# A change to a kernel

A Trainium2 kernel in Tile. Each change is traced through the code before it is run; then its result is given, and at the end why.

## The inputs

From the reference program:

~~~python
kernel_name = 'mk_xattn_ffn_d2_seqx_r4_9ff374'
~~~

The reference program's inputs, by name, type and shape:

~~~text
x: float32 [2, 512, 1024]
ctx_4096: float32 [2, 1024, 1024]
mask_BxSxS2_ff0: float32 [2, 512, 1024]
L0_xattn_x1_scale: float32 [1]
L0_xattn_x1_zp: float32 [1]
L0_xattn_x2_scale: float32 [1]
L0_xattn_x2_zp: float32 [1]
L0_ffn_W: float32 [1024, 1024]
L0_ffn_b: float32 [1024]
L0_ffn_A: float32 [8, 16, 1024]
L0_ffn_B: float32 [8, 1024, 16]
L0_ffn_router_W: float32 [8, 1024]
L0_ffn_router_b: float32 [8]
L1_xattn_wq: float32 [1024, 4096]
L1_xattn_wk: float32 [1024, 1024]
L1_xattn_wv: float32 [1024, 1024]
L1_xattn_wo: float32 [4096, 1024]
L1_ffn_W_up: float32 [1024, 1024]
L1_ffn_gate_w: float32 [4, 1024]
L1_ffn_expert_bias: float32 [4]
L1_ffn_lora_A: float32 [4, 8, 1024]
L1_ffn_lora_B: float32 [4, 1024, 8]
~~~

## The kernel

This version passes the check below.

~~~python
from contextlib import ExitStack
from itertools import chain
import numpy as np
import concourse.bass as bass
import concourse.tile as tile
from concourse import mybir
from concourse._compat import with_exitstack
from concourse.bass import ts
from concourse.masks import make_identity
F32 = mybir.dt.float32
BF16 = mybir.dt.bfloat16
AF = mybir.ActivationFunctionType
ALU = mybir.AluOpType
AX = mybir.AxisListType
P = 128
B, S, D = 2, 512, 1024
S2 = 1024
NH, NKV, DH = 32, 8, 128
GRP = NH // NKV
E0, R0 = 8, 16
E1, R1 = 4, 8
Q_START, Q_END = 179, S - 1
LORA_SCALING = 2.0
EPS = 1e-5
QMAX = 255.0
RND = 12582912.0
QMID = 128.0
NT = S // P
NC = D // P
NKT = S2 // P
HALF = 512
ATT_SCALE = float(np.float32(1.0) / np.sqrt(np.float32(DH)))
@with_exitstack
def decoder_kernel(
    ctx: ExitStack,
    tc: tile.TileContext,
    x_in: bass.AP,
    ctx_in: bass.AP,
    ctxT_in: bass.AP,
    maskT_in: bass.AP,
    qparams: dict,
    w0T: bass.AP,
    b0: bass.AP,
    a0T: bass.AP,
    bl0T: bass.AP,
    r0T: bass.AP,
    rb0: bass.AP,
    wq: bass.AP,
    wk: bass.AP,
    wv: bass.AP,
    wo: bass.AP,
    wupT: bass.AP,
    gaT: bass.AP,
    ebias: bass.AP,
    bl1T: bass.AP,
    cos_in: bass.AP,
    sin_in: bass.AP,
    out: bass.AP,
):
    nc = tc.nc
    const = ctx.enter_context(tc.tile_pool(name="const", bufs=1))
    sb = ctx.enter_context(tc.tile_pool(name="sb", bufs=1))
    ps = ctx.enter_context(tc.tile_pool(name="ps", bufs=2, space=bass.MemoryType.PSUM))
    dr = ctx.enter_context(tc.tile_pool(name="dr", bufs=1, space=bass.MemoryType.DRAM))
    n_tiles = [0]
    def new(shape, tag, bufs, dtype=F32):
        n_tiles[0] += 1
        return sb.tile(list(shape), dtype, tag=tag, name=f"{tag}_{n_tiles[0]}", bufs=bufs)
    def u8(shape, dtype=F32):
        return new(shape, "u8", 14, dtype)
    def u4(shape, dtype=F32):
        return new(shape, "u4", 17, dtype)
    def u2(shape, dtype=F32):
        return new(shape, "u2", 10, dtype)
    def small(shape):
        return new(shape, "small", 16)
    def ps_wide():
        n_tiles[0] += 1
        return ps.tile([P, D], F32, tag="wide", name=f"wide_{n_tiles[0]}", bufs=2)
    def ps_b(shape=(P, HALF), dtype=F32):
        n_tiles[0] += 1
        return ps.tile(list(shape), dtype, tag="b", name=f"b_{n_tiles[0]}", bufs=4)
    def ps_tr():
        return ps_b((P, 4, P))
    def spill(shape, name):
        return dr.tile(list(shape), F32, tag=name, name=name, bufs=1)
    ident = const.tile([P, P], F32, name="ident")
    make_identity(nc, ident)
    eps_t = const.tile([P, 1], F32, name="eps_t")
    nc.gpsimd.memset(eps_t, EPS)
    prefer = const.tile([P, E1], F32, name="prefer")
    for e in range(E1):
        nc.gpsimd.memset(prefer[:, e : e + 1], float(E1 - e))
    sel = const.tile([P, E0], F32, name="sel")
    nc.vector.tensor_reduce(sel, ident.rearrange("p (e r) -> p e r", r=R0), AX.X, ALU.add)
    qp = {}
    for name, ap in qparams.items():
        t = const.tile([P, 1], F32, name=f"qp_{name}")
        nc.gpsimd.dma_start(t, ap.partition_broadcast(P))
        qp[name] = t
    for side in ("x1", "x2"):
        t = const.tile([P, 1], F32, name=f"qp_inv_{side}")
        nc.vector.reciprocal(t, qp[f"{side}_scale"])
        qp[f"{side}_inv"] = t
    c_x1 = const.tile([P, 1], F32, name="c_x1")
    c_x2 = const.tile([P, 1], F32, name="c_x2")
    for c_t, side in ((c_x1, "x1"), (c_x2, "x2")):
        nc.vector.tensor_scalar(c_t, qp[f"{side}_zp"], -1.0, QMID, ALU.mult, ALU.add)
    kc2 = const.tile([P, 1], F32, name="kc2")
    nc.vector.tensor_scalar_mul(kc2, c_x2, float(D))
    s12 = const.tile([P, 1], F32, name="s12")
    nc.vector.tensor_tensor(s12, qp["x1_scale"], qp["x2_scale"], ALU.mult)
    ident_b = const.tile([P, P], BF16, name="ident_b")
    nc.vector.tensor_copy(ident_b, ident)
    ones_b = const.tile([P, P], BF16, name="ones_b")
    nc.vector.memset(ones_b, 1.0)
    rb_t = const.tile([P, E0], F32, name="rb_t")
    nc.gpsimd.dma_start(rb_t, rb0.partition_broadcast(P))
    eb_t = const.tile([P, E1], F32, name="eb_t")
    nc.gpsimd.dma_start(eb_t, ebias.partition_broadcast(P))
    r0_t = const.tile([P, NC, E0], F32, name="r0_t")
    nc.gpsimd.dma_start(r0_t, r0T.rearrange("(c p) e -> p c e", p=P))
    NGA = E1 + E1 * R1
    ga_t = const.tile([P, NC, NGA], F32, name="ga_t")
    nc.gpsimd.dma_start(ga_t, gaT.rearrange("(c p) e -> p c e", p=P))
    cos_t = [const.tile([P, HALF], F32, name="cos_t"), None]
    sin_t = [const.tile([P, HALF], F32, name="sin_t"), None]
    evac = [0]
    def copy_out(dst, src):
        evac[0] += 1
        if evac[0] % 2:
            nc.scalar.copy(dst, src)
        else:
            nc.vector.tensor_copy(dst, src)
    def moments(x_t, mv):
        stats = small([P, 2, 6])
        for i in range(2):
            nc.vector.bn_stats(stats[:, i, :], x_t[:, ts(i, HALF)])
        nc.vector.bn_aggr(mv, stats)
    def scaled(x_t, mean, rstd):
        h = u4([P, D])
        nc.vector.tensor_scalar(h, x_t, mean, rstd, ALU.subtract, ALU.mult)
        return h
    def layernorm(x_t):
        mv = small([P, 2])
        moments(x_t, mv)
        rstd = small([P, 1])
        nc.scalar.activation(rstd, mv[:, 1:2], AF.Sqrt, bias=eps_t)
        nc.vector.reciprocal(rstd, rstd)
        return scaled(x_t, mv[:, 0:1], rstd)
    def all_moments(b):
        mv, ready = small([P, NT, 2]), []
        for t in range(NT):
            moments(rows(b, t), mv[:, t, :])
            yield ready
        rstd = small([P, NT])
        nc.scalar.activation(rstd, mv[:, :, 1], AF.Sqrt, bias=eps_t)
        yield ready
        nc.vector.reciprocal(rstd, rstd)
        ready += [(mv[:, t, 0:1], rstd[:, t : t + 1]) for t in range(NT)]
        yield ready
    def quantized(dst, src, side):
        nc.vector.tensor_scalar(
            src, src, qp[f"{side}_inv"], qp[f"{side}_zp"], ALU.mult, ALU.add
        )
        nc.vector.tensor_scalar(src, src, 0.0, QMAX, ALU.max, ALU.min)
        nc.vector.tensor_scalar(dst, src, RND, RND + QMID, ALU.add, ALU.subtract)
    def transposed(src, dsts):
        tr = ps_wide().rearrange("p (i n) -> p i n", n=P)
        for i in range(NC):
            nc.tensor.transpose(tr[:, i, :], src[:, ts(i, P)], ident)
        nc.scalar.copy(dsts[0], tr[:, 0:4, :])
        nc.vector.tensor_copy(dsts[1], tr[:, 4:8, :])
    def rope(dst, acc, half, scale):
        for _ in rope_steps(dst, acc, half, scale):
            pass
    def rope_steps(dst, acc, half, scale):
        rot = u2([P, HALF])
        nc.scalar.activation(rot[0:64, :], acc[64:128, :], AF.Copy, scale=scale)
        nc.scalar.activation(rot[64:128, :], acc[0:64, :], AF.Copy, scale=scale)
        yield
        nc.vector.scalar_tensor_tensor(
            dst, acc, scale, cos_t[half], ALU.mult, ALU.mult
        )
        nc.vector.tensor_tensor(rot, rot, sin_t[half], ALU.mult)
        nc.vector.tensor_tensor(dst, dst, rot, ALU.add)
    def left_sums(eng, *args):
        return last_of(left_steps(eng, *args))
    def right_sums(eng, *args):
        return last_of(right_steps(eng, *args))
    def last_of(steps):
        for result in steps:
            pass
        return result
    def left_steps(eng, a11, a12, a21, a22, fresh):
        s1 = fresh()
        eng.tensor_tensor(s1, a21, a22, ALU.add)
        yield
        s2 = fresh()
        eng.tensor_tensor(s2, s1, a11, ALU.subtract)
        yield
        eng.tensor_tensor(a21, a11, a21, ALU.subtract)
        yield
        s4 = fresh()
        eng.tensor_tensor(s4, a12, s2, ALU.subtract)
        yield [a11, a12, s4, a22, s1, s2, a21]
    def right_steps(eng, b11, b12, b21, b22, fresh):
        t1 = fresh()
        eng.tensor_tensor(t1, b12, b11, ALU.subtract)
        yield
        t2 = fresh()
        eng.tensor_tensor(t2, b22, t1, ALU.subtract)
        yield
        eng.tensor_tensor(b12, b22, b12, ALU.subtract)
        yield
        t4 = fresh()
        eng.tensor_tensor(t4, b21, t2, ALU.subtract)
        yield [b11, b21, b22, t4, t1, t2, b12]
    def seven(product, emit):
        banks = {}
        for i in (1, 2, 6, 7, 5, 4, 3):
            first = {2: 1, 4: 7, 3: 5}.get(i, i)
            if i == first:
                banks[i] = ps_b()
            acc = banks[first]
            product(i, acc, i == first)
            if i == 1:
                u, c22, c21 = u2([P, HALF]), None, None
                nc.scalar.copy(u, acc)
            elif i == 2:
                emit(0, 0, acc)
            elif i == 6:
                nc.vector.tensor_tensor(u, u, acc, ALU.add)
            elif i == 7:
                c22 = u2([P, HALF])
                nc.vector.tensor_tensor(c22, u, acc, ALU.add)
            elif i == 5:
                nc.vector.tensor_tensor(c22, c22, acc, ALU.add)
                emit(1, 1, c22)
            elif i == 4:
                c21 = u2([P, HALF])
                nc.vector.tensor_tensor(c21, u, acc, ALU.add)
                emit(1, 0, c21)
            else:
                nc.vector.tensor_tensor(u, u, acc, ALU.add)
                emit(0, 1, u)
            yield
    def seven_onto(product, place, order=(1, 6, 2, 7, 5, 4, 3)):
        banks = {}
        for i in order:
            first = {2: 1, 4: 7, 3: 5}.get(i, i)
            if i == first:
                banks[i] = ps_b()
            acc = banks[first]
            product(i, acc, i == first)
            if i == 1:
                u = u2([P, HALF])
                nc.scalar.copy(u, acc)
            elif i == 6:
                nc.vector.tensor_tensor(u, u, acc, ALU.add)
            else:
                c = place(*{2: (0, 0), 7: (1, 1), 5: (1, 1), 4: (1, 0), 3: (0, 1)}[i])
                nc.vector.tensor_tensor(c, c, acc, ALU.add)
                if i != 2 and i != 7:
                    nc.gpsimd.tensor_tensor(c, c, u, ALU.add)
            yield
    def pair(a, b):
        for _ in range(2):
            next(a)
            yield
            next(b)
            yield
        yield from a
        yield from b
    def weave(main, side, every, skip=0):
        for i, _ in enumerate(main):
            if i >= skip and (i - skip) % every == 0:
                next(side, None)
    def advance(stretches, n):
        for _ in range(n):
            next(stretches)
    def accumulate(acc, pairs, start):
        for k, (lhsT, rhs) in enumerate(pairs):
            nc.tensor.matmul(
                acc,
                lhsT,
                rhs,
                start=start and k == 0,
                stop=k == len(pairs) - 1,
                skip_group_check=True,
            )
    def quad_weights(dram, q):
        raw = []
        for mh in range(2):
            for ch in range(2):
                w = u4([P, 4, 256])
                nc.sync.dma_start(w, dram[q, mh, ch])
                raw.append(w)
        return quad_sums(raw)
    def quad_sums(raw):
        return left_sums(nc.vector, *raw, lambda: u4([P, 4, 256]))
    x = [None] * B
    def rows(b, t):
        return x[b][t // 2][:, t % 2, :]
    def halves():
        return [u8([P, 2, D]) for _ in range(2)]
    kT_d = [[spill([P, S2], f"kT{b}_{g}") for g in range(NKV)] for b in range(B)]
    v_d = [[spill([P, NKT, 256], f"v{b}_{g}") for g in range(NKV // 2)] for b in range(B)]
    x_d = [[spill([P, 2, D], f"x{b}_{i}") for i in range(2)] for b in range(B)]
    q_d = [[spill([P, S], f"q{b}_{hd}") for hd in range(NH)] for b in range(B)]
    wo_d = [{i: spill([P, 2, HALF], f"wo{g}_{i}") for i in (4, 5, 6, 7)} for g in range(NKV)]
    def context_quarter(b, ch, kh, queue):
        t = u8([P, 4, HALF])
        queue.dma_start(
            t,
            ctxT_in[b, ts(ch, 4 * P), ts(kh, HALF)].rearrange("(c p) n -> p c n", p=P),
        )
        return t
    def context_sums(quarters):
        return right_sums(nc.vector, *quarters, lambda: u8([P, 4, HALF]))
    def quantized_product(b):
        x[b] = halves()
        for t in range(NT):
            nc.sync.dma_start(rows(b, t), x_in[b, ts(t, P), :])
        q2 = [u8([P, 4, D], BF16) for _ in range(2)]
        for k in range(NKT):
            c_t = u4([P, D])
            nc.sync.dma_start(c_t, ctx_in[b, ts(k, P), :])
            quantized(q2[k // 4][:, k % 4, :], c_t, "x2")
            if k % 2:
                yield
        x1T = u8([P, NC, S], BF16)
        rsum, l1s = [], []
        def turned(t):
            tr = ps_wide().bitcast(BF16)[:, 0 : NC * P].rearrange("p (c n) -> p c n", c=NC)
            for c in range(NC):
                nc.tensor.transpose(tr[:, c, :], l1s[t][:, ts(c, P)], ident_b)
            copy_out(x1T[:, :, ts(t, P)], tr)
        for t in range(NT):
            h = layernorm(rows(b, t))
            l1 = u2([P, D], BF16)
            quantized(l1, h, "x1")
            r = small([P, 1])
            nc.scalar.activation(h, l1, AF.Copy, accum_out=r)
            nc.vector.tensor_scalar(r, r, c_x2, None, ALU.mult)
            rsum.append(r)
            l1s.append(l1)
            if t > 1:
                turned(t - 2)
            yield
        turned(NT - 2)
        yield
        turned(NT - 1)
        cs = ps_wide()
        for n in range(2):
            for k in range(NKT):
                nc.tensor.matmul(
                    cs[:, ts(n, HALF)],
                    ones_b,
                    q2[k // 4][:, k % 4, ts(n, HALF)],
                    start=(k == 0),
                    stop=(k == NKT - 1),
                )
        csum = u4([P, D])
        nc.vector.tensor_scalar(csum, cs, kc2, c_x1, ALU.add, ALU.mult)
        yield
        for t in range(NT):
            acc = ps_wide()
            for n in range(2):
                for c in range(NC):
                    nc.tensor.matmul(
                        acc[:, ts(n, HALF)],
                        x1T[:, c, ts(t, P)],
                        q2[c // 4][:, c % 4, ts(n, HALF)],
                        start=(c == 0),
                        stop=(c == NC - 1),
                    )
            y = u4([P, D])
            nc.vector.scalar_tensor_tensor(y, acc, rsum[t], csum, ALU.add, ALU.add)
            xs = rows(b, t)
            nc.vector.scalar_tensor_tensor(xs, y, s12, xs, ALU.mult, ALU.add)
            yield
    def keys(b, q, ctx_ops, w):
        def group(m):
            def product(i, acc, start):
                accumulate(
                    acc,
                    [(w[i - 1][:, c, ts(m, P)], ctx_ops[i - 1][:, c, :]) for c in range(4)],
                    start,
                )
            def emit(i, j, src):
                dst = u2([P, HALF]) if (i, j) == (0, 0) else src
                rope(dst, src, j, 1.0)
                nc.sync.dma_start(kT_d[b][4 * q + 2 * i + m][:, ts(j, HALF)], dst)
            return seven(product, emit)
        return group(0), group(1)
    def values(b, q, ctx_ops, w):
        def blocks(kp):
            def product(i, acc, start):
                for n in range(2):
                    accumulate(
                        acc[:, ts(n, 256)],
                        [
                            (ctx_ops[i - 1][:, c, ts(2 * kp + n, P)], w[i - 1][:, c, :])
                            for c in range(4)
                        ],
                        start and n == 0,
                    )
            def emit(i, j, src):
                if (i, j) == (0, 0):
                    dst = u2([P, HALF])
                    nc.scalar.copy(dst, src)
                    src = dst
                nc.sync.dma_start(
                    v_d[b][2 * q + i][:, 4 * j + 2 * kp : 4 * j + 2 * kp + 2, :],
                    src.rearrange("p (k n) -> p k n", k=2),
                )
            return seven(product, emit)
        return blocks(0), blocks(1)
    def transposed_norm(b, places, ready=None):
        h = None
        for t in range(NT + 1):
            ahead = None
            if t < NT:
                ahead = scaled(rows(b, t), *ready[t]) if ready else layernorm(rows(b, t))
            if t:
                transposed(h, [places[j][t - 1] for j in range(2)])
            h = ahead
            yield
    def normed(b, tile, n, ready=None):
        if n == 2:
            hs = [tile([P, 4, S]) for _ in range(2)]
            quarters = [[hs[ch][:, :, ts(th, 256)] for ch in range(2)] for th in range(2)]
        else:
            quarters = [[tile([P, 4, 256]) for _ in range(2)] for _ in range(2)]
        steps = transposed_norm(
            b,
            [[quarters[t // 2][j][:, :, ts(t % 2, P)] for t in range(NT)] for j in range(2)],
            ready,
        )
        return quarters, steps
    def token_sums(quarters, fresh):
        return left_sums(
            nc.vector, quarters[0][0], quarters[0][1], quarters[1][0], quarters[1][1], fresh
        )
    def chunk(quarters, c, t):
        return quarters[t // 2][c // 4][:, c % 4, ts(t % 2, P)]
    def matrix(dram, tile, n):
        parts = []
        for i in range(4 // n):
            quarters = []
            for ch in range(2):
                for nh in range(2):
                    t = tile([P, n, HALF])
                    nc.sync.dma_start(
                        t,
                        dram[4 * P * ch + n * P * i : 4 * P * ch + n * P * (i + 1), ts(nh, HALF)].rearrange(
                            "(c p) n -> p c n", p=P
                        ),
                    )
                    quarters.append(t)
            parts.append(right_sums(nc.vector, *quarters, lambda: tile([P, n, HALF])))
        return lambda i, c: parts[c // n][i - 1][:, c % n, :]
    def linear(b, h_ops, w_ops, tT, bl):
        def blocks(s):
            lora = {2: (0, 0), 4: (1, 0), 5: (1, 1), 3: (2, 1)}
            def product(i, acc, start):
                pairs = [
                    (h_ops[i - 1][:, c, ts(s, P)], w_ops(i, c))
                    for c in range(4)
                ]
                if i in lora:
                    th, nh = lora[i]
                    pairs.append((tT()[th][:, ts(s, P)], bl[:, ts(nh, HALF)]))
                accumulate(acc, pairs, start)
            return seven_onto(
                product,
                lambda i, j: rows(b, 2 * i + s)[:, ts(j, HALF)],
                (1, 2, 6, 7, 5, 4, 3),
            )
        return pair(blocks(0), blocks(1))
    def split_tokens(tT, diff):
        nc.vector.tensor_tensor(diff, tT[:, 0:256], tT[:, 256:S], ALU.subtract)
        return tT[:, 0:256], tT[:, 256:S], diff
    def routed(b, quarters, a_t, b_t, result):
        for t in range(NT):
            nc.gpsimd.tensor_tensor(rows(b, t), rows(b, t), b_t, ALU.add)
        qm = small([P, 2, NC])
        for j in range(2):
            cs = slice(4 * j, 4 * j + 4)
            nc.vector.tensor_reduce(
                qm[:, 0, cs], quarters[0][j][:, :, Q_START:], AX.X, ALU.add
            )
            nc.vector.tensor_reduce(
                qm[:, 1, cs], quarters[1][j][:, :, : Q_END - 256], AX.X, ALU.add
            )
        nc.vector.tensor_tensor(qm[:, 0, :], qm[:, 0, :], qm[:, 1, :], ALU.add)
        nc.vector.tensor_scalar_mul(qm[:, 0, :], qm[:, 0, :], 1.0 / (Q_END - Q_START))
        yield
        yield
        racc = ps_b()
        for c in range(NC):
            nc.tensor.matmul(
                racc[:, :E0],
                qm[:, 0, c : c + 1].to_broadcast([P, P]),
                r0_t[:, c, :],
                start=(c == 0),
                stop=(c == NC - 1),
            )
        lg = small([P, E0])
        nc.vector.tensor_tensor(lg, racc[:, :E0], rb_t, ALU.add)
        nmx = small([P, 1])
        nc.vector.tensor_reduce(nmx, lg, AX.X, ALU.max, negate=True)
        ssum = small([P, 1])
        nc.scalar.activation(lg, lg, AF.Exp, bias=nmx, accum_out=ssum)
        nc.vector.reciprocal(ssum, ssum)
        nc.vector.tensor_tensor(lg, lg, sel, ALU.mult)
        rt = small([P, 1])
        nc.vector.tensor_reduce(rt, lg, AX.X, ALU.add)
        nc.vector.tensor_scalar(rt, rt, ssum, LORA_SCALING, ALU.mult, ALU.mult)
        yield
        yield
        yield
        tacc = ps_b()
        for th in range(2):
            for c in range(NC):
                nc.tensor.matmul(
                    tacc[:, ts(th, 256)],
                    a_t[:, c, :],
                    quarters[th][c // 4][:, c % 4, :],
                    start=(c == 0),
                    stop=(c == NC - 1),
                )
        tT, diff = u2([P, S]), u2([P, 256])
        nc.vector.tensor_scalar(tT, tacc, rt, None, ALU.mult)
        result[b] = split_tokens(tT, diff)
        yield
    def queries(q, h_ops, w, later=None):
        def head(m):
            def product(i, acc, start):
                accumulate(
                    acc,
                    [(w[i - 1][:, c, ts(m, P)], h_ops[i - 1][:, c, :]) for c in range(4)],
                    start,
                )
            def finish(i, j, src):
                dst = u2([P, HALF]) if (i, j) == (0, 0) else src
                yield from rope_steps(dst, src, 0, ATT_SCALE)
                nc.sync.dma_start(q_d[j][4 * q + 2 * i + m], dst)
            def emit(i, j, src):
                steps = finish(i, j, src)
                next(steps)
                if later is None:
                    next(steps, None)
                else:
                    later.append(steps)
            return seven(product, emit)
        return head(0), head(1)
    def output_sums(g):
        raw = []
        for kh in range(2):
            t = u8([P, 2, 2, HALF])
            nc.sync.dma_start(
                t,
                wo[ts(2 * g + kh, 2 * P), :].rearrange("(i p) (j n) -> p j i n", p=P, j=2),
            )
            raw.append(t)
        sums = u8([P, 2, 2, HALF])
        places = iter([sums[:, 0], sums[:, 1], raw[1][:, 0]])
        ops = right_sums(
            nc.vector, raw[0][:, 0], raw[0][:, 1], raw[1][:, 0], raw[1][:, 1], lambda: next(places)
        )
        for i in (4, 5, 6, 7):
            nc.sync.dma_start(wo_d[g][i], ops[i - 1])
    def output_operand(g, i):
        t = u4([P, 2, HALF])
        if i < 4:
            kh, nh = {1: (0, 0), 2: (1, 0), 3: (1, 1)}[i]
            nc.sync.dma_start(
                t,
                wo[ts(2 * g + kh, 2 * P), ts(nh, HALF)].rearrange("(i p) n -> p i n", p=P),
            )
        else:
            nc.sync.dma_start(t, wo_d[g][i])
        return t
    def over_partitions(src, op, negate=False):
        src = src.rearrange("p (q t) -> p t q", t=NT)
        tr = ps_wide()[:, 0:HALF].rearrange("p (t q) -> p t q", t=NT)
        for t in range(NT):
            nc.tensor.transpose(tr[:, t, :], src[:, t, :], ident)
        r = small([P, NT])
        nc.vector.tensor_reduce(r, tr, AX.X, op, negate=negate)
        return r
    def to_row(col):
        n_tiles[0] += 1
        row = dr.tile([S], F32, tag="row", name=f"row_{n_tiles[0]}", bufs=8)
        nc.scalar.dma_start(row.rearrange("(p t) -> p t", t=NT), col)
        return row
    def from_row(row):
        t = u2([P, S])
        nc.scalar.dma_start(t, row.partition_broadcast(P))
        return t
    mask = [None] * 4
    class Head:
        def __init__(self, n, kv, oT):
            self.b, self.hd = n // NH, n % NH
            self.kT, self.v = kv
            self.oT = oT
            self.qT = u2([P, S])
            nc.sync.dma_start(self.qT, q_d[self.b][self.hd])
            self.e = []
        def scores(self, j):
            if j % 2 == 0:
                self.e.append(u8([P, 4, S]))
            sc = ps_wide()
            for n in range(2):
                nc.tensor.matmul(
                    sc[:, ts(n, HALF)],
                    self.kT[:, ts(2 * j + n, P)],
                    self.qT,
                    start=True,
                    stop=True,
                )
            if self.hd == 0:
                mask[j] = u4([P, 2, S])
                nc.sync.dma_start(
                    mask[j],
                    maskT_in[self.b, ts(j, 2 * P), :].rearrange("(k p) q -> p k q", p=P),
                )
            js = slice(2 * (j % 2), 2 * (j % 2) + 2)
            nc.vector.tensor_tensor(
                self.e[j // 2][:, js, :], sc.rearrange("p (k q) -> p k q", k=2), mask[j], ALU.add
            )
        def tree(self):
            e = self.e
            m = self.m = u4([P, 2, S])
            nc.vector.tensor_tensor(m, e[0][:, 0:2, :], e[0][:, 2:4, :], ALU.max)
            yield
            nc.vector.tensor_tensor(m, m, e[1][:, 0:2, :], ALU.max)
            yield
            nc.vector.tensor_tensor(m, m, e[1][:, 2:4, :], ALU.max)
            yield
            nc.vector.tensor_tensor(m[:, 0, :], m[:, 0, :], m[:, 1, :], ALU.max)
            yield
        def turn_maximum(self):
            self.nmx = over_partitions(self.m[:, 0, :], ALU.max, True)
            self.nmx = to_row(self.nmx)
        def turn_sum(self):
            den = over_partitions(self.d[:, 0, :], ALU.add)
            nc.vector.reciprocal(den, den)
            self.den = to_row(den)
        def place_maximum(self):
            self.nmf = ps_b()
            nc.scalar.copy(self.nmf, self.nmx)
        def exponential(self, j):
            e = self.e[j]
            nc.vector.tensor_tensor(
                e, e, self.nmf.unsqueeze(1).to_broadcast([P, 4, S]), ALU.add
            )
            nc.scalar.activation(e, e, AF.Exp)
            if j == 0:
                d = self.d = u4([P, 2, S])
                nc.gpsimd.tensor_tensor(d, e[:, 0:2, :], e[:, 2:4, :], ALU.add)
            else:
                d = self.d
                nc.gpsimd.tensor_tensor(d, d, e[:, 0:2, :], ALU.add)
                nc.gpsimd.tensor_tensor(d, d, e[:, 2:4, :], ALU.add)
                nc.gpsimd.tensor_tensor(d[:, 0, :], d[:, 0, :], d[:, 1, :], ALU.add)
        def attend(self, j):
            if j == 0:
                self.acc = ps_b()
            for k in range(4 * j, 4 * j + 4):
                nc.tensor.matmul(
                    self.acc,
                    self.v[:, k, :],
                    self.e[j][:, k % 4, :],
                    start=(k == 0),
                    stop=(k == NKT - 1),
                )
            if j:
                nc.scalar.copy(self.oT, self.acc)
        def normalize(self):
            nc.gpsimd.tensor_tensor(self.oT, self.oT, self.den, ALU.mult)
    def projection(b, o_ops, w_ops):
        for s in range(2):
            def product(i, acc, start):
                accumulate(
                    acc,
                    [(o_ops[i - 1][:, h, ts(s, P)], w_ops[i][:, h, :]) for h in range(2)],
                    start,
                )
            yield from seven_onto(product, lambda i, j: rows(b, 2 * i + s)[:, ts(j, HALF)])
    def attention(extra):
        total = B * NH
        heads, outs, kv = {}, {}, {}
        stretches = iter(())
        def begin(n):
            if n >= total:
                return
            gg = n // GRP
            if gg not in kv:
                b, g = gg // NKV, gg % NKV
                kT = u4([P, S2])
                nc.sync.dma_start(kT, kT_d[b][g])
                v = u4([P, NKT, DH])
                nc.sync.dma_start(v, v_d[b][g // 2][:, :, ts(g % 2, DH)])
                kv[gg] = kT, v
                outs[gg] = u8([P, GRP, S])
            heads[n] = Head(n, kv[gg], outs[gg][:, n % GRP, :])
        begin(0)
        for n in range(-2, total + GRP + 1):
            new, mid, old = heads.get(n + 2), heads.get(n + 1), heads.get(n)
            begin(n + 3)
            if new:
                for j in range(4):
                    new.scores(j)
            yield
            if n - 1 in heads:
                heads.pop(n - 1).normalize()
            if n == GRP - 1 or n == NH:
                x[n // NH] = halves()
                for t, d in zip(x[n // NH], x_d[n // NH]):
                    nc.sync.dma_start(t, d)
            if GRP <= n <= total and n % GRP == 0:
                oT = outs.pop(n // GRP - 1)
                sums = u8([P, 3, 2, 256])
                places = iter(range(3))
                o_ops = left_sums(
                    nc.gpsimd,
                    oT[:, 0:2, 0:256],
                    oT[:, 2:4, 0:256],
                    oT[:, 0:2, 256:S],
                    oT[:, 2:4, 256:S],
                    lambda: sums[:, next(places)],
                )
                following = n // GRP - 1, o_ops
            tree = new.tree() if new else iter(())
            k = (n - 1) % GRP
            if n > GRP and k == 0:
                gg, o_ops = following
                stretches = projection(gg // NKV, o_ops, dict(w_ops))
            for _ in range(3 + k % 2):
                next(stretches, None)
                next(tree, None)
            if n > GRP and gg + 1 < B * NKV:
                for i in {2: (1, 6, 2), 3: (7, 5, 4, 3)}.get(k, ()):
                    w_ops[i] = output_operand((gg + 1) % NKV, i)
            for _ in range(extra.pop(n, 0)):
                next(extra["products"])
                next(tree, None)
            if n == GRP:
                w_ops = {i: output_operand(0, i) for i in (1, 6, 2, 7, 5, 4, 3)}
            for steps in (tree, *extra["later"]):
                for _ in steps:
                    pass
            extra["later"].clear()
            yield
            if mid:
                mid.place_maximum()
            if old:
                old.turn_sum()
                old.attend(0)
            if mid:
                mid.exponential(0)
            if old:
                old.den = from_row(old.den)
            if new:
                new.turn_maximum()
            if mid:
                mid.exponential(1)
            if new:
                new.nmx = from_row(new.nmx)
            if old:
                old.attend(1)
            yield
    def gated(quarters):
        zT, diff = u2([P, S]), u2([P, 256])
        gaccs = []
        for t in range(NT):
            if t % 2 == 0:
                gacc2 = ps_b((P, 2, 256))
            gacc = gacc2[:, t % 2]
            for c in range(NC):
                nc.tensor.matmul(
                    gacc[:, :NGA],
                    chunk(quarters, c, t),
                    ga_t[:, c, :],
                    start=(c == 0),
                    stop=(c == NC - 1),
                )
            gaccs.append(gacc)
        zs = []
        for t, gacc in enumerate(gaccs):
            lg = small([P, E1])
            nc.vector.tensor_tensor(lg, gacc[:, :E1], eb_t, ALU.add)
            mx = small([P, 1])
            nc.vector.tensor_reduce(mx, lg, AX.X, ALU.max)
            nc.vector.tensor_scalar(lg, lg, mx, None, ALU.is_equal)
            nc.vector.tensor_tensor(lg, lg, prefer, ALU.mult)
            nc.vector.tensor_reduce(mx, lg, AX.X, ALU.max)
            nc.vector.tensor_scalar(lg, lg, mx, None, ALU.is_equal)
            if t % 2 == 0:
                z2 = u2([P, 2, P])
                nc.gpsimd.memset(z2, 0.0)
            z = z2[:, t % 2]
            nc.vector.tensor_tensor(
                z[:, : E1 * R1].rearrange("p (e r) -> p e r", r=R1),
                gacc[:, E1:NGA].rearrange("p (e r) -> p e r", r=R1),
                lg.unsqueeze(2).to_broadcast([P, E1, R1]),
                ALU.mult,
            )
            zs.append(z)
        yield
        tr = ps_tr()
        for t, z in enumerate(zs):
            nc.tensor.transpose(tr[:, t, :], z, ident)
        nc.vector.tensor_copy(zT, tr.rearrange("p t n -> p (t n)"))
        yield split_tokens(zT, diff)
    ctx.enter_context(tc.manual_schedule(engines={mybir.EngineType.PE}))
    wk_raw = [[u4([P, 4, 256]) for _ in range(4)] for _ in range(2)]
    ctx_raw = [u8([P, 4, HALF]) for _ in range(4)]
    def load_weight(q, mh, ch):
        nc.sync.dma_start(wk_raw[q][2 * mh + ch], wk[q, mh, ch])
    def load_context(queue, ch, kh, cs):
        queue.dma_start(
            ctx_raw[2 * ch + kh][:, cs, :],
            ctxT_in[0, ts(ch, 4 * P), ts(kh, HALF)].rearrange("(c p) n -> p c n", p=P)[:, cs, :],
        )
    for c in range(4):
        cs = slice(c, c + 1)
        nc.sync.dma_start(wk_raw[0][0][:, cs, :], wk[0, 0, 0][:, cs, :])
        load_context(nc.scalar, 0, 0, cs)
    load_weight(0, 0, 1)
    load_context(nc.scalar, 1, 0, slice(0, 2))
    load_context(nc.sync, 1, 0, slice(2, 4))
    load_weight(1, 0, 0)
    load_weight(1, 0, 1)
    nc.sync.dma_start(cos_t[0], cos_in[:, 0:HALF])
    nc.sync.dma_start(sin_t[0], sin_in[:, 0:HALF])
    for ch in range(2):
        load_weight(0, 1, ch)
        load_context(nc.sync, ch, 1, slice(0, 4))
    late = u4([P, 2, HALF])
    nc.sync.dma_start(late[:, 0, :], cos_in[:, HALF:S2])
    nc.sync.dma_start(late[:, 1, :], sin_in[:, HALF:S2])
    cos_t[1], sin_t[1] = late[:, 0, :], late[:, 1, :]
    for ch in range(2):
        load_weight(1, 1, ch)
    ctx_ops = [ctx_raw[0], ctx_raw[2]] + [None] * 5
    w = [wk_raw[q][0:2] + [None] * 5 for q in range(2)]
    first = [keys(0, q, ctx_ops, w[q]) for q in range(2)]
    with tc.manual_schedule(engines={mybir.EngineType.DVE}):
        rights = right_steps(nc.vector, *ctx_raw, lambda: u8([P, 4, HALF]))
        lefts = left_steps(nc.vector, *wk_raw[0], lambda: u4([P, 4, 256]))
        advance(rights, 2)
        advance(lefts, 2)
        for g in first[0]:
            next(g)
        next(first[0][0])
        next(rights)
        next(lefts)
        next(first[0][1])
        w[0][:] = next(lefts)
        ctx_ops[:] = next(rights)
        for _ in range(2):
            for g in first[1]:
                next(g)
    w[1][:] = quad_sums(wk_raw[1])
    side = chain(quantized_product(0), quantized_product(1))
    for b in range(B):
        if b == 1:
            ctx_raw = [context_quarter(1, ch, kh, nc.scalar) for ch in range(2) for kh in range(2)]
            w = quad_weights(wk, 0)
            ctx_ops = context_sums(ctx_raw)
        for i, stage in enumerate((keys, keys, values, values)):
            if b == 0 and i < 2:
                main = chain(*first[i])
            else:
                main = pair(*stage(b, i % 2, ctx_ops, w))
            weave(main, side, 2, 8 if b == 0 and i == 0 else 0)
            if i < 3 and (b, i) != (0, 0):
                w = quad_weights((wk, wv)[(i + 1) // 2], (i + 1) % 2)
            if i == 1 and b == 1:
                for _ in side:
                    pass
                ab_t = u8([P, 2, D])
                a_t, b_t = ab_t[:, 0].rearrange("p (c m) -> p c m", c=NC), ab_t[:, 1]
                nc.sync.dma_start(a_t, a0T.rearrange("(c p) m -> p c m", p=P))
                nc.gpsimd.dma_start(b_t, b0.partition_broadcast(P))
                tT = [None] * B
                hs, steps = normed(0, u8, 2)
                side = chain(steps, routed(0, hs, a_t, b_t, tT))
    for _ in side:
        pass
    def eights():
        places = (t[:, 2 * i : 2 * i + 2, :] for t in (u8([P, 4, S]), u8([P, 4, S])) for i in range(2))
        return lambda: next(places).rearrange("p c (i n) -> p (c i) n", i=2)
    hb = [[], []]
    def query_norm(b):
        hb[b] = [u8([P, 4, S]) for _ in range(2)]
        return transposed_norm(
            b, [[hb[b][j][:, :, ts(t, P)] for t in range(NT)] for j in range(2)]
        )
    bl_t = u8([P, D])
    nc.sync.dma_start(bl_t, bl0T)
    w_ops = matrix(w0T, u4, 2)
    for b in range(B):
        main = linear(b, token_sums(hs, eights()), w_ops, lambda: tT[b], bl_t)
        if b == 0:
            hs, steps = normed(1, u8, 2)
            side = chain(steps, routed(1, hs, a_t, b_t, tT))
        else:
            side = query_norm(0)
        weave(main, side, 1 + b, 3)
        for _ in side:
            pass
    def put_away(b):
        for t, d in zip(x[b], x_d[b]):
            nc.sync.dma_start(d, t)
    put_away(0)
    w = [quad_weights(wq, 0), quad_weights(wq, 1)]
    side = query_norm(1)
    h_ops = [hb[0][0], hb[0][1]] + [None] * 5
    early = [head for q in range(2) for head in queries(q, h_ops, w[q])]
    for _ in range(2):
        for head in early:
            next(head)
            next(side, None)
    put_away(1)
    h_ops[:] = right_sums(
        nc.vector, hb[0][0], hb[1][0], hb[0][1], hb[1][1], lambda: u8([P, 4, HALF])
    )
    later = []
    for q in range(NH // 4):
        heads = (
            early[2 * q : 2 * q + 2]
            if q < 2
            else queries(q, h_ops, w, later if q == NH // 4 - 1 else None)
        )
        main = chain(*heads) if q < 2 else pair(*heads)
        for g in ((0,), (1,), (2,), (3,), (4,), (5,), (6, 7), ())[q]:
            output_sums(g)
        if q < NH // 4 - 1:
            for _ in main:
                pass
            if q > 0:
                w = quad_weights(wq, q + 1)
    extra = {-2: 3, -1: 2, 0: 2, 1: 2, 2: 2, 3: 2, 4: 1}
    steps = attention({**extra, "products": main, "later": later})
    with tc.manual_schedule(
        engines={
            mybir.EngineType.DVE,
            mybir.EngineType.Activation,
            mybir.EngineType.Pool,
        }
    ):
        for _ in range(3 * (B * NH - 5)):
            next(steps)
        stats = all_moments(0)
        for _ in range(NT):
            for _ in range(2):
                next(steps)
            ready = next(stats)
            next(steps)
        next(steps)
        next(stats)
        next(steps)
        next(stats)
        hs, norms = normed(0, u8, 2, ready)
        next(norms)
        next(steps)
    for _ in range(2):
        next(steps)
        for _ in range(2):
            next(steps)
            next(norms)
    gates = gated(hs)
    next(gates)
    for _ in range(2):
        next(steps)
    zTs = [next(gates), None]
    bl_t = u4([P, D])
    nc.sync.dma_start(bl_t, bl1T)
    w_ops = matrix(wupT, u8, 4)
    main = linear(0, token_sums(hs, lambda: u4([P, 4, 256])), w_ops, lambda: zTs[0], bl_t)
    advance(main, 4)
    for _ in range(3):
        next(steps)
    advance(main, 3)
    for _ in steps:
        pass
    hs, norms = normed(1, u4, 4)
    weave(main, norms, 1, 2)
    for _ in norms:
        pass
    for t in range(NT):
        nc.sync.dma_start(out[0, ts(t, P), :], rows(0, t))
    gates = gated(hs)
    next(gates)
    main = linear(1, token_sums(hs, lambda: u4([P, 4, 256])), w_ops, lambda: zTs[1], bl_t)
    advance(main, 2)
    zTs[1] = next(gates)
    for _ in main:
        pass
    for t in range(NT):
        nc.sync.dma_start(out[1, ts(t, P), :], rows(1, t))
def rope_tables():
    inv = (1.0 / np.float32(10000.0) ** (np.arange(0, DH, 2, dtype=np.float32) / DH)).astype(
        np.float32
    )
    ang = np.arange(S2, dtype=np.float32)[None, :] * inv[:, None]
    cos, sin = np.cos(ang), np.sin(ang)
    return (
        np.ascontiguousarray(np.concatenate([cos, cos]), np.float32),
        np.ascontiguousarray(np.concatenate([-sin, sin]), np.float32),
    )
def kernel(**inputs):
    import concourse.bacc as bacc
    from concourse.bass_utils import run_bass_kernel_spmd
    a = {k: np.asarray(v) for k, v in inputs.items()}
    cos, sin = rope_tables()
    lora1 = np.zeros((P, D), np.float32)
    lora1[: E1 * R1] = a["L1_ffn_lora_B"].transpose(0, 2, 1).reshape(E1 * R1, D)
    def by_quad(w):
        n = w.shape[1] // HALF
        return w.reshape(2, 4, P, n, 2, HALF // 2).transpose(3, 4, 0, 2, 1, 5)
    given = {
        "x_in": a["x"],
        "ctx_in": a["ctx_4096"],
        "ctxT_in": a["ctx_4096"].transpose(0, 2, 1),
        "maskT_in": a["mask_BxSxS2_ff0"].transpose(0, 2, 1),
        "x1_scale": a["L0_xattn_x1_scale"],
        "x1_zp": a["L0_xattn_x1_zp"],
        "x2_scale": a["L0_xattn_x2_scale"],
        "x2_zp": a["L0_xattn_x2_zp"],
        "w0T": a["L0_ffn_W"].T,
        "b0": a["L0_ffn_b"],
        "a0T": a["L0_ffn_A"].reshape(E0 * R0, D).T,
        "bl0T": a["L0_ffn_B"].transpose(0, 2, 1).reshape(E0 * R0, D),
        "r0T": a["L0_ffn_router_W"].T,
        "rb0": a["L0_ffn_router_b"],
        "wq": by_quad(a["L1_xattn_wq"]),
        "wk": by_quad(a["L1_xattn_wk"]),
        "wv": by_quad(a["L1_xattn_wv"]),
        "wo": a["L1_xattn_wo"],
        "wupT": a["L1_ffn_W_up"].T,
        "gaT": np.concatenate(
            [a["L1_ffn_gate_w"].T, a["L1_ffn_lora_A"].reshape(E1 * R1, D).T], axis=1
        ),
        "ebias": a["L1_ffn_expert_bias"],
        "bl1T": lora1,
        "cos_in": cos,
        "sin_in": sin,
    }
    nc = bacc.Bacc("TRN2", target_bir_lowering=False, num_devices=1)
    arrays, aps = {}, {}
    for name, arr in given.items():
        arr = np.ascontiguousarray(arr)
        arrays[f"in_{name}_dram"] = arr
        aps[name] = nc.dram_tensor(
            f"in_{name}_dram", arr.shape, mybir.dt.from_np(arr.dtype), kind="ExternalInput"
        ).ap()
    qparams = {k: aps.pop(k) for k in ("x1_scale", "x1_zp", "x2_scale", "x2_zp")}
    y = nc.dram_tensor("out_0_dram", (B, S, D), F32, kind="ExternalOutput").ap()
    with tile.TileContext(nc) as tc:
        decoder_kernel(tc, qparams=qparams, out=y, **aps)
    r = run_bass_kernel_spmd(nc, [arrays], core_ids=[0])
    return r.results[0]["out_0_dram"]
~~~

## The check

Each version is built for the chip and then run in the instruction-level simulator with its race detector on. The run must end, and the outputs must be finite and agree with the reference within bounds. A version can fail by a data race, a semaphore race, a deadlock, NaN or inf, wrong values, a read of memory that it has not written, or a refusal by the build. The simulator fills memory that was never written with NaN and refuses most reads of bytes that still belong to an earlier tile. Tile gives a tile its slot at its first write; tiles of one tag take their slots in the order in which the code first writes them, while other ready work may be reordered; a deadlock over slots is found when the kernel is built.

## Change 1, to the kernel above

~~~diff
--- before.py
+++ after.py
@@ -694,6 +694,10 @@
         total = B * NH
         heads, outs, kv = {}, {}, {}
         stretches = iter(())
+        def rotate():
+            for rotation in extra["later"]:
+                next(rotation, None)
+            extra["later"].clear()
         def begin(n):
             if n >= total:
                 return
@@ -739,58 +743,59 @@
             if n > GRP and k == 0:
                 gg, o_ops = following
                 stretches = projection(gg // NKV, o_ops, dict(w_ops))
-            for _ in range(3 + k % 2):
+            for _ in range(3 + k % 2 if n > GRP else 0):
                 next(stretches, None)
                 next(tree, None)
             if n > GRP and gg + 1 < B * NKV:
                 for i in {2: (1, 6, 2), 3: (7, 5, 4, 3)}.get(k, ()):
                     w_ops[i] = output_operand((gg + 1) % NKV, i)
             for _ in range(extra.pop(n, 0)):
+                for _ in range(2):
+                    next(tree, None)
                 next(extra["products"])
-                next(tree, None)
             if n == GRP:
                 w_ops = {i: output_operand(0, i) for i in (1, 6, 2, 7, 5, 4, 3)}
-            for steps in (tree, *extra["later"]):
-                for _ in steps:
-                    pass
-            extra["later"].clear()
+            for _ in tree:
+                pass
             yield
             if mid:
                 mid.place_maximum()
             if old:
                 old.turn_sum()
+                rotate()
                 old.attend(0)
+            elif new:
+                new.turn_maximum()
             if mid:
                 mid.exponential(0)
             if old:
                 old.den = from_row(old.den)
-            if new:
-                new.turn_maximum()
+                if new:
+                    new.turn_maximum()
             if mid:
                 mid.exponential(1)
             if new:
                 new.nmx = from_row(new.nmx)
             if old:
                 old.attend(1)
+            rotate()
             yield
     def gated(quarters):
         zT, diff = u2([P, S]), u2([P, 256])
-        gaccs = []
+        gaccs = ps_wide().rearrange("p (t n) -> p t n", t=NT)
         for t in range(NT):
-            if t % 2 == 0:
-                gacc2 = ps_b((P, 2, 256))
-            gacc = gacc2[:, t % 2]
             for c in range(NC):
                 nc.tensor.matmul(
-                    gacc[:, :NGA],
+                    gaccs[:, t, :NGA],
                     chunk(quarters, c, t),
                     ga_t[:, c, :],
                     start=(c == 0),
                     stop=(c == NC - 1),
                 )
-            gaccs.append(gacc)
+            yield
         zs = []
-        for t, gacc in enumerate(gaccs):
+        for t in range(NT):
+            gacc = gaccs[:, t, :]
             lg = small([P, E1])
             nc.vector.tensor_tensor(lg, gacc[:, :E1], eb_t, ALU.add)
             mx = small([P, 1])
@@ -947,6 +952,51 @@
                 w = quad_weights(wq, q + 1)
     extra = {-2: 3, -1: 2, 0: 2, 1: 2, 2: 2, 3: 2, 4: 1}
     steps = attention({**extra, "products": main, "later": later})
+    stats = all_moments(0)
+    last = {"zT": [None] * B, "w": [None] * 7, "h": [None] * 7}
+    def turn_away():
+        last["ready"] = next(stats)
+        put_away(0)
+        hs = [u8([P, 4, S]) for _ in range(2)]
+        last["hs"] = [[hs[ch][:, :, ts(th, 256)] for ch in range(2)] for th in range(2)]
+    def fetch_row(t):
+        r = last["row"] = u4([P, D])
+        nc.sync.dma_start(r, x_d[0][t // 2][:, t % 2, :])
+    def scale_row(t):
+        mean, rstd = last["ready"][t]
+        r = last["row"]
+        nc.vector.tensor_scalar(r, r, mean, rstd, ALU.subtract, ALU.mult)
+    def turn_row(t):
+        transposed(last["row"], [last["hs"][t // 2][j][:, :, ts(t % 2, P)] for j in range(2)])
+    def fetch_weight(i, ch, nh):
+        t = last["w"][i - 1] = u8([P, 4, HALF])
+        nc.sync.dma_start(
+            t,
+            wupT[ts(ch, 4 * P), ts(nh, HALF)].rearrange("(c p) n -> p c n", p=P),
+        )
+    def fetch_rows():
+        x[0] = halves()
+        for t, d in zip(x[0], x_d[0]):
+            nc.sync.dma_start(t, d)
+    def begin_map():
+        hs = last["hs"]
+        last["h"][:2] = hs[0]
+        last["gates"] = gated(hs)
+    hooks = {(42, 0): [lambda: next(stats)], (42, 1): [turn_away]}
+    for t in range(NT):
+        hooks[(38 + t, 1)] = [lambda: next(stats)]
+        hooks[(43 + 3 * t, 2)] = [lambda t=t: fetch_row(t)]
+        hooks[(45 + 3 * t, 1)] = [lambda t=t: scale_row(t)]
+        hooks[(46 + 3 * t, 1)] = [lambda t=t: turn_row(t)]
+    hooks[(59, 2)] = [lambda: fetch_weight(1, 0, 0)]
+    hooks[(60, 2)] = [lambda: fetch_weight(2, 1, 0)]
+    hooks[(61, 2)] = [fetch_rows, begin_map]
+    hooks[(62, 1)] = [lambda: advance(last["gates"], 4)]
+    hooks[(62, 2)] = [
+        lambda: next(last["gates"]),
+        lambda: fetch_weight(7, 0, 1),
+        lambda: fetch_weight(3, 1, 1),
+    ]
     with tc.manual_schedule(
         engines={
             mybir.EngineType.DVE,
@@ -954,49 +1004,49 @@
             mybir.EngineType.Pool,
         }
     ):
-        for _ in range(3 * (B * NH - 5)):
+        for i in range(3 * (B * NH + 2)):
             next(steps)
-        stats = all_moments(0)
-        for _ in range(NT):
-            for _ in range(2):
-                next(steps)
-            ready = next(stats)
-            next(steps)
-        next(steps)
-        next(stats)
-        next(steps)
-        next(stats)
-        hs, norms = normed(0, u8, 2, ready)
-        next(norms)
-        next(steps)
+            n, phase = divmod(i, 3)
+            for act in hooks.get((n - 2, phase), ()):
+                act()
+            if (n - 2, phase) == (63, 1):
+                zTs = [next(last["gates"]), None]
+                h_ops, parts = last["h"], last["w"]
+                w_ops = lambda i, c: parts[i - 1][:, c, :]
+                bl_t = u4([P, D])
+                nc.sync.dma_start(bl_t, bl1T)
+                main = linear(0, h_ops, w_ops, lambda: zTs[0], bl_t)
+                advance(main, 2)
+    h_ops[:] = token_sums(last["hs"], lambda: u4([P, 4, 256]))
     for _ in range(2):
         next(steps)
-        for _ in range(2):
-            next(steps)
-            next(norms)
-    gates = gated(hs)
-    next(gates)
-    for _ in range(2):
-        next(steps)
-    zTs = [next(gates), None]
-    bl_t = u4([P, D])
-    nc.sync.dma_start(bl_t, bl1T)
-    w_ops = matrix(wupT, u8, 4)
-    main = linear(0, token_sums(hs, lambda: u4([P, 4, 256])), w_ops, lambda: zTs[0], bl_t)
-    advance(main, 4)
-    for _ in range(3):
-        next(steps)
-    advance(main, 3)
+    parts[:] = right_sums(
+        nc.vector, parts[0], parts[6], parts[1], parts[2], lambda: u8([P, 4, HALF])
+    )
+    advance(main, 5)
     for _ in steps:
         pass
     hs, norms = normed(1, u4, 4)
-    weave(main, norms, 1, 2)
-    for _ in norms:
+    gates = gated(hs)
+    def turned_and_gated():
+        next(norms)
+        yield
+        next(norms)
+        yield
+        for _ in range(3):
+            next(norms)
+            next(gates)
+            yield
+        next(gates)
+        yield
+        next(gates)
+        yield
+    side = turned_and_gated()
+    weave(main, side, 1)
+    for _ in side:
         pass
     for t in range(NT):
         nc.sync.dma_start(out[0, ts(t, P), :], rows(0, t))
-    gates = gated(hs)
-    next(gates)
     main = linear(1, token_sums(hs, lambda: u4([P, 4, 256])), w_ops, lambda: zTs[1], bl_t)
     advance(main, 2)
     zTs[1] = next(gates)
~~~

### Trace

**1. The diff, hunk by hunk.**
- `rotate()` steps the deferred rope generators in `extra["later"]` from phase 2 instead of phase 1. It touches u2 tiles, a "b" tile for product 2, and q_d.
- The phase-1 loop is skipped when n ≤ GRP, and the tree runs two steps before each product. `turn_maximum` moves ahead of `exponential(0)` when there is no `old`.
- `gated` replaces two "b" tiles by one "wide" tile of [P,4,256], which is two banks, and yields after each t.
- New hooks: moments of x[0] at n=38..42, `put_away(0)`, two u8 tiles `hs`, u4 rows fetched from `x_d`, four u8 weight tiles, and x[0] reloaded into two u8 tiles.
- The driver runs 198 steps under the DVE/Activation/Pool manual schedule. The first `linear` starts at (63,1).
- The tail weaves norms and gates for batch 1.

**2. Hook indices.**
`n, phase = divmod(i, 3)` with key `(n - 2, phase)`: i=0 is attention's n=-2, phase 0, and each hook runs after that phase's code. The last i=197 gives (63,2). The t loop sets keys (38..41,1), (43,46,49,52; 2), (45,48,51,54; 1) and (46,49,52,55; 1). None overwrites (42,0) or (42,1).

**3. Is x[0] final when its moments are taken?**
Projection of gg=7, the last of batch 0, starts at n=33 and runs 3+4+3+4 = 14 steps to n=36. Two halves of seven make 14, so it ends there. Moments start at (38,1). Four row steps, the square root at (42,0) and the reciprocal at (42,1) fill `ready` before `scale_row` at (45,1). That order is sound.

**4. Can x[0] be stored and re-read?**
`put_away(0)` writes `x_d[0]`; `fetch_row` and `fetch_rows` read the same DRAM tiles, whose dependencies Tile tracks. `rows(0, ·)` has no user between 42 and the reload, so the old two slots are released.

**5. Gate accumulators.**
`gaccs[:, t, :NGA]` puts t=0,1 in one bank and t=2,3 in the other. The t=1 start clears the bits of t=0, but that group is already complete, and the Trainium skill's PSUM page says `first_mm` clears bits and not data. Vector reads come after all four groups. No wrong sums arise here.

**6. Rope order.**
`next(steps)` in `emit` issues the ACT half. `rotate` resumes the DVE half and the q_d store, and then clears the list. Products end at n=4, and each q_d store is emitted long before a head of 28..31 loads it. Nothing is lost.

**7. u8 slots: the lifetimes.**
`u8` has 14 slots. Each head's `e` takes two, written by `new.scores` at iteration head−2 and released by `old.attend(1)` at iteration head. `oT` of group g is first written by `nc.scalar.copy(self.oT, self.acc)` at n=4g, end of phase 2, and is read by projection g until n=4g+8. `sums` of group g lives from n=4g+4 to 4g+8. x[1] holds two from n=32. `hs` holds two from `turn_row(0)` at (46,1) to the tail.

**8. Middle trip, n=56.**
In phase 1: e of heads 56, 57, 58 is 6; oT12 and oT13 make 2; sums12 and sums13 make 2; x[1] 2; hs 2. The total is 14, exactly full. So any extra u8 tile fits without a wait only where this count is lower.

**9. n=59 and n=60 with the weights.**
After (59,2): e60, e61 (4), oT13, oT14 (2), sums13 (1), x[1] (2), hs (2) make 11; `fetch_weight(1, 0, 0)` makes 12.
At n=60 phase 0, e62 makes 14. In phase 1, sums14 asks for a fifteenth slot. Does that lock? Pool waits for projection 13, whose last four steps (7, 5, 4, 3) follow on PE in the same phase. PE needs only DVE evacuations of its banks there, and those precede no Pool result still behind sums14: the four quarters used take their Pool add after the DVE add. Projection 13 finishes, oT13 and sums13 go, and sums14 gets its slot. This is a stall only.

**10. n=60 phase 2.**
Live: hs 2, x[1] 2, oT14, sums14, e60..e62 (6), w1 = 13. `attend(0)` and `attend(1)` of head 60 release e60: 11. Then `attend(1)` first writes oT15: 12. The (60,2) hook first writes w2: 13.

**11. n=61 phase 0: does e63 fit?**
`self.e.append(u8([P, 4, S]))` runs at j=0 and j=2. The holders are hs (2), x[1] (2), oT14, sums14, oT15 (3), e61 and e62 (4), w1 and w2 (2): 13. e63[0] takes the fourteenth. e63[1] has none. w2 is written earlier in code than e63, and tiles of one tag are first written in code order, so w2 cannot give way.

**12. What could free a slot?**
- hs and w1, w2 are read by the later `linear`, x[1] by later projections.
- oT14 and sums14 are read by projection 14, which starts at n=61 and ends at n=64; oT15 later still.
- e62 is freed at n=62. e61 is the first candidate, freed by `old.attend` in n=61 phase 2 on PE.

**13. Does PE reach `attend(61)`?**
PE follows program order under `manual_schedule(engines={PE})`, and DVE is in program order here too. PE's scores of head 63 at j=2 and j=3 fill both "wide" slots (`bufs=2`). Their only reader is the DVE `tensor_tensor` into `self.e[j // 2]`, which for j=2 waits on e63[1]. PE may issue projection 14's first three products, then meets `old.turn_sum()`, whose `over_partitions` transposes into a third `ps_wide()`. That waits for DVE. `old.attend(0)` and `old.attend(1)` stand behind it. So DVE waits for e61's slot, e61 waits for PE's `attend`, and PE waits for a wide slot that DVE must release. The circle is closed.

**14. Would the earlier code meet the same demand?**
There, x[0] and x[1] held 4, `hs` was first written after n=61, and the weights came in the tail: at n=61 phase 0 that is 4+3+6 = 13. The two early weights are what raises 13 to 15.

**15. Remaining places.**
`fetch_rows` at (61,2) and the (62,2) weights press on the same tag, later. The tail's `right_sums` order `parts[0], parts[6], parts[1], parts[2]` is (0,0), (0,1), (1,0), (1,1), matching `matrix`. The operands 1, 2 and the first two of `h` used before the sums are unmodified inputs, so no value fault appears there.

**16. Weighing.**
The slot circle at n=61 follows from fixed program orders on PE and DVE and does not depend on timing. It is met while the build assigns slots, before any value is computed. The forecast is a deadlock over u8 slots, found at build time. The remaining doubt is whether the builder lets w2's load fall behind e63.

Verdict before the run: it deadlocks (chance of passing: 12 in 100).

### Result

The version deadlocked.

~~~text
DeadlockException: Deadlock detected!
Tile u8_2282_9765 (needed by I-9769, InstTensorTensor from kernel.py::631) is waiting for a slot of tag 'u8' of pool 'sb' (bufs=14); all of that tag's slots are held by u8_1561_7055, u8_1562_7056, u8_1817_8014, u8_1818_8015, u8_2084_9020, u8_2182_9394, u8_2227_9566, u8_2230_9575, u8_2251_9652, u8_2253_9656, u8_2256_9665, u8_2259_9675, u8_2278_9754, u8_2279_9756.
Tile wide_2290_9794 (needed by I-9795, InstMatmult from kernel.py::590) is waiting for a slot of tag 'wide' of pool 'ps' (bufs=2); all of that tag's slots are held by wide_2283_9766, wide_2284_9770.
If the tiles on a line above must be live at the same time, raise bufs= for their tag or give some of them another tag.
  line 1115, in kernel: with tile.TileContext(nc) as tc:
~~~

## Trying a fix

Steps 11 to 13 found this circle. u8_2282_9765 is the second score tile of head 63. Of the 14 u8 holders, u8_2278_9754 is the weight of hook (60, 2). wide_2290_9794 is the transpose tile of turn_sum, behind wide_2283_9766 and wide_2284_9770. That weight must come after head 63's scores.

~~~diff
--- before.py
+++ after.py
@@ -990,5 +990,5 @@
         hooks[(46 + 3 * t, 1)] = [lambda t=t: turn_row(t)]
     hooks[(59, 2)] = [lambda: fetch_weight(1, 0, 0)]
-    hooks[(60, 2)] = [lambda: fetch_weight(2, 1, 0)]
+    hooks[(63, 2)] = [lambda: fetch_weight(2, 1, 0)]
     hooks[(61, 2)] = [fetch_rows, begin_map]
     hooks[(62, 1)] = [lambda: advance(last["gates"], 4)]
~~~

Without weight 2, head 63's scores bring u8 to exactly 14. attend frees two before each of fetch_rows and the (62, 2) weights, again 14, and attend(63) leaves room for weight 2 at 13. Products before that point read only weight 1. The tail keeps its count: two right sums fit, the third waits for projection 15, which does not need it. The risk is that wait, or a hidden shortage of u4 or b slots. Chance of passing: 77 in 100.

The patched version passed the check.

The run confirms that one moved fetch clears both slot waits; the patched version was not run on a chip. The patch cures the fault. It gives up fetching operand 2 early: in the code, that load now follows `attend(1)` of head 63. "That weight must come after head 63's scores" goes too far: at those scores, delaying the other weight would also leave 14. The pass does not separately test the forecast's wait of the third right sum.

## Why change 1 failed

The deciding rule is stated with the check: a tile takes its slot at its first write, and tiles of one tag are first written in code order. A prefetched weight that is first written before head 63's scores in the code, and read only after them, therefore keeps its slot through them.

Before the change, `matrix(wupT, u8, 4)` stood in the tail, after every head's scores, so no weight tile competed with a score tile there.

On a chip. The build stops while the instructions are being ordered, so no program exists and nothing reaches a chip.

The trace in hindsight. Steps 11 to 13 decided it.

Three side statements are false. Step 7 says e is "released by `old.attend(1)`": the first of the two tiles is last read in `attend(0)`. Step 9 says "the four quarters used take their Pool add": `if i != 2 and i != 7` leaves three products, 5, 4 and 3, with a Pool add. Step 15 has operand 2 and the second of `h` used before the sums: `linear` returns `pair(blocks(0), blocks(1))`, so `advance(main, 2)` issues only product 1 of each block, and product 2 comes after the sums. None of the three changes the verdict, and the last is why the patched version can fetch operand 2 as late as (63, 2).

The first result bears out step 9's stall: the build got past sums14. It also settles step 16's doubt: the second weight held a slot ahead of head 63's second score tile.

To carry over. When a change prefetches into a shared tag inside an in-order software pipeline, count the live tiles at every later first write of that tag, through the last iteration. Where the count exceeds bufs, check whether the engine that must free a slot is itself waiting on the blocked one, here through the two "wide" slots.
